# A change to a kernel

A Trainium2 kernel in raw Bass. Each change is traced through the code before it is run; then its result is given, and at the end why.

## The inputs

From the reference program:

~~~python
kernel_name = 'mk_seq_postln_d1_jaxref_r4_a786d5'
_drawn_inputs = setup_inputs
def setup_inputs(seed: int=0):
    np.random.seed(seed)
    _w = jnp.asarray
    def _L0_attn_setup():
        import jax, jax.numpy as jnp
        import numpy as np
        B, N, E, H = (2, 512, 256, 16)
        D = E // H
        LN_EPS = 1e-05
        key = jax.random.key(seed)
        k1, k2 = jax.random.split(key)
        x = jax.random.normal(k1, (B, N, E), dtype=jnp.float32)
        gamma = jnp.ones((E,), dtype=jnp.float32)
        beta = jnp.zeros((E,), dtype=jnp.float32)
        w_qkv = jax.random.normal(k2, (3 * E, E), dtype=jnp.float32) * E ** (-0.5)
        return {'x': x, 'gamma': gamma, 'beta': beta, 'w_qkv': w_qkv}
    _L0_attn_in = _L0_attn_setup()
    def _L0_ffn_setup():
        import jax, jax.numpy as jnp
        import numpy as np
        D_IN, D_HID = (256, 1024)
        def _ternary(key, shape):
            return jax.random.randint(key, shape, -1, 2).astype(jnp.float32)
        def _tlin(x, w, s):
            return jnp.einsum('bsi,oi->bso', x, w) * s
        key = jax.random.key(seed)
        ks = jax.random.split(key, 12)
        inv = lambda fan: 1.0 / np.sqrt(fan).astype(np.float32)
        return {'x': jax.random.normal(ks[0], (4, 512, D_IN), dtype=jnp.float32), 'w1_w': _ternary(ks[1], (D_HID, D_IN)), 'w1_s': jax.random.uniform(ks[2], (D_HID,), dtype=jnp.float32) * inv(D_IN), 'w2_w': _ternary(ks[3], (D_HID, D_IN)), 'w2_s': jax.random.uniform(ks[4], (D_HID,), dtype=jnp.float32) * inv(D_IN), 'h1_w': _ternary(ks[5], (D_HID, D_HID)), 'h1_s': jax.random.uniform(ks[6], (D_HID,), dtype=jnp.float32) * inv(D_HID), 'h2_w': _ternary(ks[7], (D_HID, D_HID)), 'h2_s': jax.random.uniform(ks[8], (D_HID,), dtype=jnp.float32) * inv(D_HID), 'w3_w': _ternary(ks[9], (D_IN, D_HID)), 'w3_s': jax.random.uniform(ks[10], (D_IN,), dtype=jnp.float32) * inv(D_HID)}
    _L0_ffn_in = _L0_ffn_setup()
    _d = {'L0_attn_x': _L0_attn_in['x'], 'L0_attn_gamma': _L0_attn_in['gamma'], 'L0_attn_beta': _L0_attn_in['beta'], 'L0_attn_w_qkv': _L0_attn_in['w_qkv'], 'L0_ffn_w1_w': _L0_ffn_in['w1_w'], 'L0_ffn_w1_s': _L0_ffn_in['w1_s'], 'L0_ffn_w2_w': _L0_ffn_in['w2_w'], 'L0_ffn_w2_s': _L0_ffn_in['w2_s'], 'L0_ffn_h1_w': _L0_ffn_in['h1_w'], 'L0_ffn_h1_s': _L0_ffn_in['h1_s'], 'L0_ffn_h2_w': _L0_ffn_in['h2_w'], 'L0_ffn_h2_s': _L0_ffn_in['h2_s'], 'L0_ffn_w3_w': _L0_ffn_in['w3_w'], 'L0_ffn_w3_s': _L0_ffn_in['w3_s']}
    _x0 = _d['L0_attn_x']
    _d['L0_attn_x'] = jax.random.normal(jax.random.fold_in(jax.random.key(seed), 1), (1, 4096, 256), dtype=_x0.dtype)
    del _x0
    return _d
def setup_inputs(seed=0):
    import zlib
    import numpy as np
    out = dict(_drawn_inputs(seed))
    spreads = {'L0_attn_gamma': (1.0, 0.2), 'L0_attn_beta': (0.0, 0.1)}
    factors = {'L0_ffn_w1_w': 8.0,
     'L0_ffn_w1_s': 8.0,
     'L0_ffn_w2_w': 8.0,
     'L0_ffn_w2_s': 8.0,
     'L0_ffn_h1_w': 8.0,
     'L0_ffn_h1_s': 8.0,
     'L0_ffn_h2_w': 8.0,
     'L0_ffn_h2_s': 8.0,
     'L0_ffn_w3_w': 8.0,
     'L0_ffn_w3_s': 8.0}
    for name, (base, spread) in spreads.items():
        noise = np.random.default_rng([zlib.crc32(name.encode()), seed]).standard_normal(out[name].shape)
        drawn = base * np.exp(spread * noise) if base else spread * noise
        out[name] = jnp.asarray(drawn.astype(out[name].dtype))
    for name, factor in factors.items():
        out[name] = (out[name] * factor).astype(out[name].dtype)
    return out
~~~

## The kernel

This version passes the check below. Parts that the changes do not touch are left out, as marked.

~~~python
import concourse.bass as bass
from concourse import mybir
from contextlib import ExitStack
fp32 = mybir.dt.float32
fp32r = mybir.dt.float32r
bf16 = mybir.dt.bfloat16
int32 = mybir.dt.int32
ALU = mybir.AluOpType
ACT = mybir.ActivationFunctionType
AX = mybir.AxisListType
S, E, H, FF = 4096, 256, 16, 1024
D = E // H
P = 128
EC, FC = E // P, FF // P
QB = 512
NJ = S // QB
TI = QB // P
G, GH = 4, 4
GE = GH * D
LOW_BITS = 12
WC = 2048
EPS = 1e-5
MASK = -1e30
VW = 32
ROWS = 4 * D
MROW = P - 2
NST, NMX, NPB = 3, 3, 2
AV_AFTER = 3
NQ = 4
def tiles_of(j):
    return TI * (j + 1)
TBASE = [sum(tiles_of(i) for i in range(j)) for j in range(NJ + 1)]
NT = TBASE[NJ]
def max_unit(j, n):
    h, rest = divmod(n, TI * (j + 1))
    i, c = divmod(rest, j + 1)
    return h, i, c, QB if c < j else P * (i + 1)
NEXT = NJ
def units_of(J):
    return GH * TI * (J % NJ + 1)
class Plan:
    def __init__(self, steps, preps, maxima, lead):
        self.steps, self.preps, self.maxima = steps, preps, maxima
        self.prep_at = {at: J for J, at in preps.items() if at}
        self.base = {J: sum(units_of(i) for i in maxima if i < J) for J in maxima}
        ahead = [(J, n) for J in maxima for n in range(units_of(J))]
        self.units, at = {}, 0
        for j in steps:
            T = tiles_of(j)
            goal = min(len(ahead), sum(1 for J, _ in ahead if J <= j + 1) + lead[j])
            first = NEXT_MAX_AT if j == NJ - 1 else 0
            begin, stop = at, T - 2 if T > 4 else T
            for t in range(T):
                upto = begin + (goal - begin) * max(0, min(t + 1, stop) - first) // (stop - first)
                self.units[j, t] = ahead[at:upto]
                at = upto
        self.rest = ahead[at:]
        self.misc = [(kind, J) for J in preps if not preps[J] for kind in ("qk", "v")]
        if not steps:
            self.misc += [("max", J) for J in maxima]
        for j in steps:
            for t in range(tiles_of(j)):
                if t == 0 and j > 0:
                    self.misc.append(("acc", j - 1))
                if (j, t) in self.prep_at:
                    self.misc += [("qk", self.prep_at[j, t]), ("v", self.prep_at[j, t])]
                self.misc += [("max", J) for J, n in self.units[j, t] if n == units_of(J) - 1]
        if steps:
            self.misc.append(("acc", NJ - 1))
    def prep_count(self, J):
        return 1 + list(self.preps).index(J)
    def max_count(self, J):
        return 1 + self.maxima.index(J)
    def stages(self, j, t):
        return self.prep_at.get((j, t)), self.units[j, t]
LEAD = [0, 8, 12, 16, 20, 24, 0, 0]
NEXT_MAX_AT = 14
WITHIN = {J: (J - 2, 1) for J in range(2, NJ)}
START = Plan([], {NEXT: None, NEXT + 1: None}, [NEXT], LEAD)
GROUP = Plan(range(NJ), {**WITHIN, NEXT: (NJ - 1, 6), NEXT + 1: (NJ - 1, 10)}, list(range(1, NEXT + 1)), LEAD)
LAST = Plan(range(NJ), WITHIN, list(range(1, NJ)), LEAD)
def block_kernel(nc, x, gamma, beta, wqkv, w1, s1, w2, s2, h1w, h1s, h2w, h2s, w3, s3, out):
    with ExitStack() as ctx:
        def sb(name, shape, dt=fp32):
            return ctx.enter_context(nc.sbuf_tensor(name, shape, dt))
        xres = sb("xres", [P, S // P, E])
        ident = sb("ident", [P, P])
        eps = sb("eps", [P, 1])
        low_bits = sb("low_bits", [1, 1], int32)
        banks = [ctx.enter_context(nc.psum_tensor(f"bank{i}", [P, 512], fp32)) for i in range(8)]
        with ExitStack() as own:
            def sba(name, shape, dt=fp32):
                return own.enter_context(nc.sbuf_tensor(name, shape, dt))
            xnT = sba("xnT", [P, EC, S])
            KS = sba("KS", [P, GH, S], fp32r)
            QS = sba("QS", [P, NQ, GH, QB], fp32r)
            V = sba("V", [P, S // P, GH, VW])
            qscale = sba("qscale", [P, 1])
            mask = sba("mask", [P, P], bf16)
            ident16 = sba("ident16", [P, P], bf16)
            normalise(nc, x, gamma, beta, xres, ident, eps, xnT, KS, QS, V, qscale, mask, ident16, banks)
            attend(nc, wqkv, xres, ident, xnT, KS, QS, V, qscale, mask, ident16, banks,
                   (w1, w2, h1w, h2w, w3), low_bits)
        inexact = nc.values_load(low_bits[0:1, 0:1], min_val=0, max_val=2 ** LOW_BITS - 1)
# ... lines 105 to 110 left out
def clear(nc, sems):
    for s in sems:
        nc.gpsimd.sem_clear(s)
    nc.all_engine_barrier()
def normalise(nc, x, gamma, beta, xres, ident, eps, xnT, KS, QS, V, qscale, mask, ident16, banks):
    with ExitStack() as ctx:
        def sem(name):
            return ctx.enter_context(nc.semaphore(name))
        def sb(name, shape, dt=fp32):
            return ctx.enter_context(nc.sbuf_tensor(name, shape, dt))
# ... lines 121 to 137 left out
        block = ctx.enter_context(nc.Block())
        @block.sync
        def _(sp):
            sp.dma_start(gb[:, 0, :], gamma).then_inc(const_load, 16)
            sp.dma_start(gb[:, 1, :], beta).then_inc(const_load, 16)
            for c in range(NJ):
                sp.dma_start(xres[:, TI * c:TI * (c + 1), :],
                             x[0, QB * c:QB * (c + 1), :].rearrange("(t p) e -> p t e", p=P)).then_inc(x_load[c], 16)
        @block.gpsimd
        def _(pool):
            pool.memset(ident[:, :], 0.0).then_inc(zeroed, 1)
            pool.memset(mask[:, :], 0.0).then_inc(zeroed, 1)
            pool.memset(eps[:, :], EPS).then_inc(consts, 1)
            pool.memset(qscale[:, :], float(D) ** -0.5).then_inc(zeroed, 1)
            pool.wait_ge(zeroed, 3)
            pool.affine_select(out=ident[:, :], in_=ident[:, :], compare_op=ALU.not_equal, fill=1.0, base=0,
                               pattern=[[-1, P]], channel_multiplier=1).then_inc(consts, 1)
            pool.affine_select(out=mask[:, :], in_=mask[:, :], compare_op=ALU.is_ge, fill=MASK, base=0,
                               pattern=[[-1, P]], channel_multiplier=1).then_inc(consts, 1)
            pool.affine_select(out=qscale[:, :], in_=qscale[:, :], compare_op=ALU.is_gt, fill=1.0, base=GE,
                               pattern=[[0, 1]], channel_multiplier=-1).then_inc(consts, 1)
            pool.memset(V[:, :, :, :], 0.0).then_inc(zeroed, 1)
            pool.wait_ge(zeroed, 4)
            pool.memset(V[:, :, :, D:D + 1], 1.0).then_inc(consts, 1)
            pool.wait_ge(consts, 5)
            pool.memset(KS[ROWS:P, :, :].bitcast(fp32), 0.0).then_inc(zeroed, 1)
            pool.wait_ge(zeroed, 5)
            pool.memset(QS[ROWS:P, :, :, :].bitcast(fp32), 0.0).then_inc(zeroed, 1)
            pool.wait_ge(zeroed, 6)
            low = KS[P - 32:P, :, :]
            pool.affine_select(out=low, in_=low.bitcast(fp32), compare_op=ALU.is_gt, fill=1.0, base=MROW - (P - 32),
                               pattern=[[0, GH], [0, S]], channel_multiplier=-1).then_inc(consts, 1)
        @block.scalar
        def _(act):
            act.wait_ge(const_load, 32)
            def deviation(c):
                act.wait_ge(stat_done, 2 * TI * (c + 1))
                act.activation(std[:, :, :], mv[:, :, 1:2], ACT.Sqrt, bias=eps[:, :]).then_inc(std_done, 1)
            act.wait_ge(consts, 1)
            deviation(0)
            for c in range(NJ):
                if c < NJ - 1:
                    deviation(c + 1)
                for f in range(EC):
                    act.wait_ge(xnt_ready, EC * c + f + 1)
                    act.activation(xnT[:, f, QB * c:QB * (c + 1)], banks[(EC * c + f) % 4][:, :], ACT.Identity,
                                   scale=gb[:, 0, f:f + 1], bias=gb[:, 1, f:f + 1]).then_inc(xnt_done, 1)
        @block.vector
        def _(dve):
            for c in range(NJ):
                base = 2 * TI * c
                dve.wait_ge(x_load[c], 16)
                for i in range(TI):
                    dve.bn_stats(stats[:, i, :], xres[:, TI * c + i, :]).then_inc(stat_done, 1)
                dve.wait_ge(stat_done, base + TI)
                for i in range(TI):
                    dve.bn_aggr(mv[:, i, :], stats[:, i, :]).then_inc(stat_done, 1)
                dve.wait_ge(std_done, c + 1)
                dve.reciprocal(rstd[:, :, :], std[:, :, :]).then_inc(rstd_done, 1)
                dve.wait_ge(rstd_done, c + 1)
                if c >= 2:
                    dve.wait_ge(xnt_ready, EC * (c - 1))
                for i in range(TI):
                    dve.tensor_scalar(xn[:, c % 2, i, :], xres[:, TI * c + i, :], mv[:, i, 0:1], rstd[:, i, :],
                                      ALU.subtract, ALU.mult).then_inc(xn_done, 1)
            dve.wait_ge(consts, 2)
            dve.tensor_copy(ident16[:, :], ident[:, :]).then_inc(cast_done, 1)
        @block.tensor
        def _(pe):
            pe.wait_ge(consts, 2)
            for c in range(NJ):
                pe.wait_ge(xn_done, TI * (c + 1))
                for f in range(EC):
                    n = EC * c + f
                    if n >= 4:
                        pe.wait_ge(xnt_done, n - 3)
                    for i in range(TI):
                        last = pe.transpose(banks[n % 4][:, P * i:P * (i + 1)],
                                            xn[:, c % 2, i, P * f:P * (f + 1)], ident[:, :])
                    last.then_inc(xnt_ready, 1)
def attend(nc, wqkv, xres, ident, xnT, KS, QS, V, qscale, mask, ident16, banks, ff_weights, low_bits):
    with ExitStack() as ctx:
        sems = []
        def sem(name):
            sems.append(ctx.enter_context(nc.semaphore(name)))
            return sems[-1]
        def sb(name, shape, dt=fp32):
            return ctx.enter_context(nc.sbuf_tensor(name, shape, dt))
        PR = sb("PR", [P, NPB, GH, QB])
        wg = sb("wg", [P, EC, 3 * GE])
        qk_hi = sb("qk_hi", [P, QB], fp32r)
        qk_lo = sb("qk_lo", [P, QB], fp32r)
        acc_sb = sb("acc_sb", [P, QB])
        pm = sb("pm", [P, GH * TI, NJ])
        rowmax = sb("rowmax", [P, GH * TI])
        mneg = sb("mneg", [P, 2, GH * TI], fp32r)
        mrow = sb("mrow", [2 * GH * TI, P], fp32r)
        recip = sb("recip", [P, TI, GH, 1])
        attn = sb("attn", [P, TI, GH, D])
        low_row = sb("low_row", [1, P])
        low_part = sb("low_part", [P, 1])
# ... lines 239 to 241 left out
        ST, MX, ACC, MISC = banks[0:NST], banks[NST:NST + NMX], banks[6], banks[7]
# ... lines 243 to 249 left out
        mx_ready = sem("mx_ready")
        mx_done = sem("mx_done")
        rowmax_done = sem("rowmax_done")
        mneg_hi = sem("mneg_hi")
        mneg_done = sem("mneg_done")
        mt_ready = sem("mt_ready")
        mrow_done = sem("mrow_done")
        max_stacked = sem("max_stacked")
        st_ready = sem("st_ready")
        exp_done = sem("exp_done")
        masked = sem("masked")
        av_done = sem("av_done")
        acc_done = sem("acc_done")
        at_ready = sem("at_ready")
        recip_done = sem("recip_done")
        attn_done = sem("attn_done")
        res_done = sem("res_done")
        first_chunk = sem("first_chunk")
        chunk_load = [sem(f"chunk_load{i}") for i in range(2)]
        or_done = sem("or_done")
        row_load = sem("row_load")
        def st_count(j, t, h):
            return GH * (TBASE[j] + t) + h + 1
        def st_bank(j, t, h):
            return ST[(st_count(j, t, h) - 1) % NST]
        def tile_count(j, t):
            return TBASE[j] + t + 1
        def weight_chunks():
            for w in ff_weights:
                r = WC // w.shape[1]
                for at in range(0, w.shape[0], P * r):
                    yield w[at:at + P * r, :].rearrange("(p r) f -> p (r f)", r=r).bitcast(int32)
        n_chunks = len(list(weight_chunks()))
        def program(g, plan):
            block = ctx_g.enter_context(nc.Block())
            @block.sync
            def _(sp):
                def load_weights():
                    if NJ - 1 in plan.preps:
                        sp.wait_ge(v_ready, plan.prep_count(NJ - 1))
                    sp.dma_start(wg[:, :, :], wqkv[bass.ds(g + 1, 1), :, :].rearrange("o p (c f) -> p (o c) f", c=EC))\
                      .then_inc(wg_load, 16)
                def stack(j, part, rows_q, rows_k):
                    for r in rows_q:
                        for h in range(GH):
                            sp.dma_start(QS[r * D:(r + 1) * D, j % NQ, h, :].bitcast(fp32),
                                         part[h * D:(h + 1) * D, :].bitcast(fp32)).then_inc(stacked, 16)
                    for r in rows_k:
                        for h in range(GH):
                            sp.dma_start(KS[r * D:(r + 1) * D, h, QB * j:QB * (j + 1)].bitcast(fp32),
                                         part[GE + h * D:GE + (h + 1) * D, :].bitcast(fp32)).then_inc(stacked, 16)
                def stack_block(J):
                    sp.wait_ge(hi_done, plan.prep_count(J))
                    stack(J % NJ, qk_hi, (0, 2), (0, 1))
                    sp.wait_ge(lo_done, plan.prep_count(J))
                    stack(J % NJ, qk_lo, (1, 3), (2, 3))
                def stack_max(J):
                    j = J % NJ
                    sp.wait_ge(mrow_done, plan.max_count(J))
                    for part in range(2):
                        sp.dma_start(QS[MROW + part:MROW + part + 1, j % NQ, :, :].bitcast(fp32),
                                     mrow[part * GH * TI:(part + 1) * GH * TI, :].bitcast(fp32)).then_inc(max_stacked, 16)
                if not plan.steps:
                    load_weights()
                    for J in plan.preps:
                        stack_block(J)
                    for J in plan.maxima:
                        stack_max(J)
                for j in plan.steps:
                    for t in range(tiles_of(j)):
                        if (j, t) == (NJ - 2, 0) and NEXT in plan.preps:
                            load_weights()
                        prepared, units = plan.stages(j, t)
                        if prepared:
                            stack_block(prepared)
                        for J, n in units:
                            if n == units_of(J) - 1:
                                stack_max(J)
                if plan is LAST:
                    sp.wait_ge(v_ready, plan.prep_count(NJ - 1))
                    for n, chunk in enumerate(weight_chunks()):
                        if n == 0:
                            sp.dma_start(ored, chunk).then_inc(first_chunk, 16)
                            continue
                        if n >= 3:
                            sp.wait_ge(or_done, n - 2)
                        sp.dma_start(chunks[n % 2], chunk).then_inc(chunk_load[n % 2], 16)
                    sp.wait_ge(or_done, n_chunks + 2)
                    sp.dma_start(low_row[:, :], low_part[:, :]).then_inc(row_load, 16)
                if NEXT in plan.preps:
                    sp.wait_ge(wg_load, 16)
                sp.wait_ge(stacked, 16 * 32 * len(plan.preps))
                sp.wait_ge(max_stacked, 32 * len(plan.maxima))
            @block.gpsimd
            def _(pool):
                for j in plan.steps:
                    for i in range(TI):
                        t = TI * j + i
                        pool.wait_ge(exp_done, st_count(j, t, GH - 1))
                        diag = PR[:, t % NPB, :, P * i:P * (i + 1)]
                        pool.affine_select(out=diag, in_=diag, compare_op=ALU.is_ge, fill=0.0, base=0,
                                           pattern=[[0, GH], [1, P]], channel_multiplier=-1).then_inc(masked, 1)
            @block.scalar
            def _(act):
                def prepare(J):
                    j, count = J % NJ, plan.prep_count(J)
                    act.wait_ge(qk_ready, count)
                    if count > 1:
                        act.wait_ge(stacked, 16 * 32 * (count - 1))
                    act.activation(qk_hi[:, :], MISC[:, :], ACT.Copy, scale=qscale[:, :]).then_inc(hi_done, 1)
                    act.wait_ge(v_ready, count)
                    act.activation(V[:, TI * j:TI * (j + 1), :, 0:D],
                                   MISC[:, 0:TI * GE].rearrange("p (i h d) -> p i h d", i=TI, h=GH),
                                   ACT.Copy).then_inc(v_done, 1)
                def copy_max(J):
                    count = plan.max_count(J)
                    act.wait_ge(mt_ready, count)
                    if count > 1:
                        act.wait_ge(max_stacked, 32 * (count - 1))
                    act.activation(mrow[:, :], MISC[0:2 * GH * TI, 0:P], ACT.Copy).then_inc(mrow_done, 1)
                def copy_acc(j):
                    act.wait_ge(av_done, tile_count(j, tiles_of(j) - 1))
                    if j >= 1:
                        act.wait_ge(at_ready, j)
                    act.activation(acc_sb[:, :], ACC[:, :], ACT.Copy).then_inc(acc_done, 1)
                if not plan.steps:
                    for J in plan.preps:
                        prepare(J)
                    for J in plan.maxima:
                        copy_max(J)
                for j in plan.steps:
                    for t in range(tiles_of(j)):
                        prepared, units = plan.stages(j, t)
                        off = max(0, P * (t - TI * j))
                        for h in range(GH):
                            act.wait_ge(st_ready, st_count(j, t, h))
                            if h == 0 and tile_count(j, t) > NPB:
                                act.wait_ge(av_done, tile_count(j, t) - NPB)
                            act.activation(PR[:, t % NPB, h, off:QB], st_bank(j, t, h)[:, off:QB], ACT.Exp)\
                               .then_inc(exp_done, 1)
                        if prepared:
                            prepare(prepared)
                        for J, n in units:
                            if n == units_of(J) - 1:
                                copy_max(J)
                    copy_acc(j)
            @block.vector
            def _(dve):
                def split(J):
                    count = plan.prep_count(J)
                    dve.wait_ge(hi_done, count)
                    if count > 1:
                        dve.wait_ge(stacked, 16 * 32 * (count - 1))
                    dve.scalar_tensor_tensor(out=qk_lo[:, :], in0=MISC[:, :], scalar=qscale[:, :],
                                             in1=qk_hi[:, :].bitcast(fp32), op0=ALU.mult, op1=ALU.subtract)\
                       .then_inc(lo_done, 1)
                def maximum(J, n):
                    h, i, c, width = max_unit(J % NJ, n)
                    v = plan.base[J] + n
                    dve.wait_ge(mx_ready, v + 1)
                    dve.reduce_max(pm[:, h * TI + i, c:c + 1], MX[v % NMX][:, 0:width], AX.X).then_inc(mx_done, 1)
                def row_maximum(J):
                    j, count = J % NJ, plan.max_count(J)
                    dve.wait_ge(mx_done, plan.base[J] + units_of(J))
                    dve.tensor_reduce(rowmax[:, :], pm[:, :, 0:j + 1], axis=AX.X, op=ALU.max).then_inc(rowmax_done, 1)
                    dve.wait_ge(rowmax_done, count)
                    if count > 1:
                        dve.wait_ge(mt_ready, count - 1)
                    dve.tensor_scalar(mneg[:, 0, :], rowmax[:, :], -1.0, None, ALU.mult).then_inc(mneg_hi, 1)
                    dve.wait_ge(mneg_hi, count)
                    dve.scalar_tensor_tensor(out=mneg[:, 1, :], in0=rowmax[:, :], scalar=-1.0,
                                             in1=mneg[:, 0, :].bitcast(fp32), op0=ALU.mult, op1=ALU.subtract)\
                       .then_inc(mneg_done, 1)
                def attention_out(j):
                    dve.wait_ge(at_ready, j + 1)
                    sums = MISC[:, :].rearrange("p (i h w) -> p i h w", i=TI, h=GH)
                    dve.reciprocal(recip[:, :, :, :], sums[:, :, :, D:D + 1]).then_inc(recip_done, 1)
                    dve.wait_ge(recip_done, j + 1)
                    dve.tensor_tensor(attn[:, :, :, :], sums[:, :, :, 0:D],
                                      recip[:, :, :, :].broadcast_to([P, TI, GH, D]), ALU.mult).then_inc(attn_done, 1)
                    dve.wait_ge(attn_done, j + 1)
                    own = xres[:, TI * j:TI * (j + 1), bass.ds(g * GE, GE)]
                    dve.tensor_tensor(own, own, attn[:, :, :, :].rearrange("p i h d -> p i (h d)"), ALU.add)\
                       .then_inc(res_done, 1)
                def test_weights():
# ... lines 435 to 440 left out
                    dve.wait_ge(or_done, n_chunks - 1)
                    dve.tensor_scalar(ored, ored, 2 ** LOW_BITS - 1, None, ALU.bitwise_and).then_inc(or_done, 1)
                    dve.wait_ge(or_done, n_chunks)
                    dve.tensor_reduce(low_max[:, :], ored, axis=AX.X, op=ALU.max).then_inc(or_done, 1)
                    dve.wait_ge(or_done, n_chunks + 1)
                    dve.tensor_copy(low_part[:, :], low_max[:, :]).then_inc(or_done, 1)
                    dve.wait_ge(row_load, 16)
                    dve.tensor_reduce(low_bits[:, :], low_row[:, :], axis=AX.X, op=ALU.max).then_inc(or_done, 1)
                    dve.wait_ge(or_done, n_chunks + 3)
                if not plan.steps:
                    for J in plan.preps:
                        split(J)
                    for J, n in plan.rest:
                        maximum(J, n)
                    for J in plan.maxima:
                        row_maximum(J)
                for j in plan.steps:
                    for t in range(tiles_of(j)):
                        prepared, units = plan.stages(j, t)
                        for J, n in units:
                            maximum(J, n)
                            if n == units_of(J) - 1:
                                row_maximum(J)
                        if t == 0 and j > 0:
                            attention_out(j - 1)
                        if prepared:
                            split(prepared)
                if plan is LAST:
                    test_weights()
                if plan.steps:
                    attention_out(NJ - 1)
            @block.tensor
            def _(pe):
                def misc_free(kind, j):
                    at = plan.misc.index((kind, j))
                    if at == 0:
                        return
                    kind, j = plan.misc[at - 1]
                    if kind == "qk":
                        pe.wait_ge(lo_done, plan.prep_count(j))
# ... lines 481 to 486 left out
                def project(J):
                    j = J % NJ
                    if J == NEXT:
                        pe.wait_ge(wg_load, 16)
                    misc_free("qk", J)
                    for c in range(EC):
                        last = pe.matmul(MISC[:, :], wg[:, c, 0:2 * GE], xnT[:, c, QB * j:QB * (j + 1)],
                                         start=(c == 0), stop=(c == EC - 1))
                    last.then_inc(qk_ready, 1)
                    misc_free("v", J)
                    for i in range(TI):
                        at = QB * j + P * i
                        for c in range(EC):
                            last = pe.matmul(MISC[:, GE * i:GE * (i + 1)], xnT[:, c, at:at + P],
                                             wg[:, c, 2 * GE:3 * GE], start=(c == 0), stop=(c == EC - 1))
                    last.then_inc(v_ready, 1)
                def maximum(J, n):
                    j = J % NJ
                    h, i, c, width = max_unit(j, n)
                    v = plan.base[J] + n
                    if n == 0 and J in plan.preps:
                        pe.wait_ge(stacked, 16 * 32 * plan.prep_count(J))
                    if v >= NMX:
                        pe.wait_ge(mx_done, v - NMX + 1)
                    diagonal = c == j
                    last = pe.matmul(MX[v % NMX][:, 0:width], QS[0:MROW, j % NQ, h, P * i:P * (i + 1)],
                                     KS[0:MROW, h, QB * c:QB * c + width], start=True, stop=not diagonal)
                    if diagonal:
                        last = pe.matmul(MX[v % NMX][:, width - P:width], ident16[:, :], mask[:, :],
                                         start=False, stop=True)
                    last.then_inc(mx_ready, 1)
                def transpose_max(J):
                    misc_free("max", J)
                    pe.wait_ge(mneg_done, plan.max_count(J))
                    pe.transpose(MISC[0:2 * GH * TI, 0:P], mneg[:, :, :].rearrange("p a n -> p (a n)").bitcast(fp32),
                                 ident[:, :]).then_inc(mt_ready, 1)
                def score(j, t, h):
                    off = max(0, P * (t - TI * j))
                    if t == 0 and h == 0 and j in plan.maxima:
                        pe.wait_ge(max_stacked, 32 * plan.max_count(j))
                    if st_count(j, t, h) > NST:
                        pe.wait_ge(exp_done, st_count(j, t, h) - NST)
                    pe.matmul(st_bank(j, t, h)[:, off:QB], KS[:, h, P * t:P * (t + 1)], QS[:, j % NQ, h, off:QB],
                              start=True, stop=True).then_inc(st_ready, 1)
                def product(j, t):
                    off = max(0, P * (t - TI * j))
                    if t == 0:
                        if j >= 1:
                            pe.wait_ge(acc_done, j)
                        if j in plan.preps:
                            pe.wait_ge(v_done, plan.prep_count(j))
                    if t >= TI * j:
                        pe.wait_ge(masked, t + 1)
                    pe.wait_ge(exp_done, st_count(j, t, GH - 1))
                    for h in range(GH):
                        last = pe.matmul(ACC[VW * h:VW * (h + 1), off:QB], V[:, t, h, :], PR[:, t % NPB, h, off:QB],
                                         start=(t == 0), stop=(t == tiles_of(j) - 1))
                    last.then_inc(av_done, 1)
                def transpose_acc(j):
                    misc_free("acc", j)
                    pe.wait_ge(acc_done, j + 1)
                    for i in range(TI):
                        last = pe.transpose(MISC[:, P * i:P * (i + 1)], acc_sb[:, P * i:P * (i + 1)], ident[:, :])
                    last.then_inc(at_ready, 1)
                if not plan.steps:
                    for J in plan.preps:
                        project(J)
                    for J, n in plan.rest:
                        maximum(J, n)
                    for J in plan.maxima:
                        transpose_max(J)
                for j in plan.steps:
                    for t in range(tiles_of(j)):
                        prepared, units = plan.stages(j, t)
                        for h in range(GH):
                            score(j, t, h)
                            for J, n in units[len(units) * h // GH:len(units) * (h + 1) // GH]:
                                maximum(J, n)
                            if h == AV_AFTER and t > 0:
                                product(j, t - 1)
                        if t == 0 and j > 0:
                            transpose_acc(j - 1)
                        if prepared:
                            project(prepared)
                        for J, n in units:
                            if n == units_of(J) - 1:
                                transpose_max(J)
                    product(j, tiles_of(j) - 1)
                if plan.steps:
                    transpose_acc(NJ - 1)
        with ExitStack() as ctx_g:
            program(-1, START)
        clear(nc, sems)
        with nc.Fori(0, G - 1) as g:
            with ExitStack() as ctx_g:
                program(g, GROUP)
            clear(nc, sems)
        with ExitStack() as ctx_g:
            program(G - 1, LAST)
def feed_forward_exact(nc, w1, s1, w2, s2, h1w, h1s, h2w, h2s, w3, s3, out, xres, ident, eps, banks):
    with ExitStack() as ctx:
        sems = []
        def sem(name, kept=False):
            s = ctx.enter_context(nc.semaphore("e_" + name))
            if not kept:
                sems.append(s)
            return s
        def sb(name, shape, dt=fp32):
            return ctx.enter_context(nc.sbuf_tensor("e_" + name, shape, dt))
        NB = 4
        NR, NTMP = 6, 4
        RING, TB = banks[0:NR], banks[6:8]
        UNITS = 3 * FC
        NS = 2 * TI
        NY = 3 * TI
# ... lines 602 to 607 left out
        s3_sb = sb("s3_sb", [P, E])
        x1T = sb("x1T", [P, 2, EC, QB], fp32r)
        hid = sb("hid", [P, 2, 2, FC, QB], fp32r)
        tmp = sb("tmp", [P, NTMP, QB])
        y = sb("y", [P, TI, E])
        stats = sb("stats", [P, TI, 6])
# ... lines 614 to 619 left out
        yrstd = sb("y_rstd_sb", [P, TI, 1])
        w_load = [sem(f"w_load{i}", kept=True) for i in range(5)]
        s_load = sem("s_load", kept=True)
        x1_stat = sem("x1_stat")
# ... lines 624 to 646 left out
        def program(b):
            block = ctx_b.enter_context(nc.Block())
            @block.sync
            def _(sp):
                for T in range(NB):
                    sp.wait_ge(o_done, T + 1)
                    sp.dma_start(out_v[bass.ds(NB * b + T, 1), :, :, :].rearrange("o p t e -> p (o t) e"),
                                 y[:, :, :]).then_inc(stored, 16)
                sp.wait_ge(stored, 16 * NB)
            @block.gpsimd
            def _(pool):
                pool.wait_ge(stored, 16 * NB)
            @block.scalar
            def _(act):
                def std_x1(T):
                    act.wait_ge(x1_stat, NS * (T + 1))
                    act.activation(std[:, :, :], mv[:, :, 1:2], ACT.Sqrt, bias=eps[:, :]).then_inc(x1_std, 1)
                def std_y(T):
                    act.wait_ge(y_stat, NY * (T + 1))
                    act.activation(ystd[:, :, :], ymv[:, :, 1:2], ACT.Sqrt, bias=eps[:, :]).then_inc(y_std, 1)
                def copy_x1T(T):
                    for f in range(EC):
                        act.wait_ge(x1t_ready, EC * T + f + 1)
                        act.activation(x1T[:, 0, f, :], TB[f][:, :], ACT.Copy).then_inc(x1t_hi, 1)
                def gated_hi(T, o):
                    act.wait_ge(glu_done, FC * T + o + 1)
                    act.activation(hid[:, T % 2, 0, o, :], tmp[:, unit(T, o) % NTMP, :], ACT.Copy).then_inc(hi_done, 1)
                def tmp_free(u):
                    if u >= NTMP:
                        act.wait_ge(parts_done, u - NTMP + 1)
                std_x1(0)
                copy_x1T(0)
                for T in range(NB):
                    for o in range(FC):
                        act.wait_ge(glu_ready, FC * T + o + 1)
                        tmp_free(unit(T, o))
                        act.activation(tmp[:, unit(T, o) % NTMP, :], RING[2 * (o % 3)][:, :], ACT.Silu,
                                       scale=s_sb[:, 0, o:o + 1]).then_inc(silu_done, 1)
                        if o > 0:
                            gated_hi(T, o - 1)
                    gated_hi(T, FC - 1)
                    for n in range(2 * FC):
                        u = unit(T, FC + n)
                        act.wait_ge(hid_ready, 2 * FC * T + n + 1)
                        tmp_free(u)
                        act.activation(tmp[:, u % NTMP, :], RING[(4 + n) % NR][:, :], ACT.Gelu,
                                       scale=s_sb[:, 2 + n // FC, n % FC:n % FC + 1]).then_inc(gelu_done, 1)
                        if n == 4:
                            if T > 0:
                                std_y(T - 1)
                            if T < NB - 1:
                                std_x1(T + 1)
                    if T < NB - 1:
                        copy_x1T(T + 1)
                std_y(NB - 1)
# ... lines 702 to 843 left out
        with ExitStack() as ctx_l:
            block = ctx_l.enter_context(nc.Block())
            @block.sync
            def _(sp):
                for v, s in enumerate((s1, s2, h1s, h2s)):
                    sp.dma_start(s_sb[:, v, :], s).then_inc(s_load, 16)
                sp.dma_start(s3_sb[:, :], s3.rearrange("(o e) -> o e", o=1).broadcast_to([P, E])).then_inc(s_load, 16)
                sp.wait_ge(s_load, 16 * 5)
            @block.gpsimd
            def _(pool):
                for n, (dst, src) in enumerate(((w1_sb, w1), (w2_sb, w2), (h1_sb, h1w), (h2_sb, h2w), (w3_sb, w3))):
                    pool.dma_start(dst[:, :, :], src.rearrange("(c p) f -> p c f", p=P)).then_inc(w_load[n], 16)
                for n in range(5):
                    pool.wait_ge(w_load[n], 16)
        out_v = out.rearrange("o (b t p) e -> b p (o t) e", p=P, t=TI)
        with nc.Fori(0, NJ // NB) as b:
# ... lines 860 to 862 left out
def feed_forward(nc, w1, s1, w2, s2, h1w, h1s, h2w, h2s, w3, s3, out, xres, ident, eps, banks):
    with ExitStack() as ctx:
        sems = []
        def sem(name, kept=False):
            s = ctx.enter_context(nc.semaphore(name))
            if not kept:
                sems.append(s)
            return s
        def sb(name, shape, dt=fp32):
            return ctx.enter_context(nc.sbuf_tensor(name, shape, dt))
# ... lines 873 to 893 left out
        NR = 6
        RING, TB = banks[0:NR], banks[6:8]
        NS, NY = 2 * TI, 3 * TI
# ... lines 897 to 919 left out
            def _(sp):
                for T in range(2):
                    sp.wait_ge(o_done, T + 1)
                    sp.dma_start(out_v[bass.ds(2 * b + T, 1), :, :, :].rearrange("o p t e -> p (o t) e"),
                                 o_sb[:, T, :, :]).then_inc(stored, 16)
                sp.wait_ge(stored, 32)
            @block.scalar
            def _(act):
                def copy_x1T(T):
                    for f in range(EC):
                        act.wait_ge(x1t_ready, EC * T + f + 1)
                        act.activation(x1T[:, T, f, :], TB[f][:, :], ACT.Copy).then_inc(x1t_done, 1)
                def std_x1(T):
                    act.wait_ge(x1_stat, NS * (T + 1))
                    act.activation(std[:, :, :], mv[:, :, 1:2], ACT.Sqrt, bias=eps[:, :]).then_inc(x1_std, 1)
                def std_y(T):
                    act.wait_ge(y_stat, NY * (T + 1))
                    act.activation(ystd[:, :, :], ymv[:, :, 1:2], ACT.Sqrt, bias=eps[:, :]).then_inc(y_std, 1)
                std_x1(0)
                copy_x1T(0)
                for T in range(2):
                    for o in range(FC):
                        n = FC * T + o
                        act.wait_ge(glu_ready, n + 1)
                        if n >= 2:
                            act.wait_ge(glu_done, n - 1)
                        act.activation(gate[:, n % 2, :], RING[2 * (o % 3)][:, :], ACT.Silu,
                                       scale=s_sb[:, 0, o:o + 1]).then_inc(silu_done, 1)
                    if T == 0:
                        std_x1(1)
                    else:
                        std_y(0)
                    for layer in range(2):
                        for o in range(FC):
                            n = FC * layer + o
                            act.wait_ge(hid_ready, 2 * FC * T + n + 1)
                            if T == 1 and layer == 1 and o == 0:
                                act.wait_ge(y_ready, TI)
                            act.activation(hid[:, layer + 1, o, :], RING[(4 + n) % NR][:, :], ACT.Gelu,
                                           scale=s_sb[:, 2 + layer, o:o + 1]).then_inc(gelu_done, 1)
                    if T == 0:
                        copy_x1T(1)
                    else:
                        std_y(1)
# ... lines 964 to 1063 left out
            def _(sp):
                for v, s in enumerate((s1, s2, h1s, h2s)):
                    sp.dma_start(s_sb[:, v, :], s).then_inc(s_load, 16)
                sp.dma_start(s3_sb[:, :], s3.rearrange("(o e) -> o e", o=1).broadcast_to([P, E])).then_inc(s_load, 16)
                for n, (dst, src) in enumerate(((w1_sb, w1), (w2_sb, w2), (h1_sb, h1w), (h2_sb, h2w), (w3_sb, w3))):
                    sp.dma_start(dst[:, :, :], src.rearrange("(c p) f -> p c f", p=P)).then_inc(w_load[n], 16)
                sp.wait_ge(s_load, 16 * 5)
                for n in range(5):
                    sp.wait_ge(w_load[n], 16)
# ... lines 1073 to 1077 left out
_OUTS = [((1, S, E), "float32")]
def kernel(**inputs):
# ... lines 1080 to 1085 left out
    def by_chunk(v):
        return _np.asarray(v).reshape(-1, P).T
# ... lines 1088 to 1098 left out
    for name, a in laid.items():
        a = _np.ascontiguousarray(a)
        arrays[f"in_{name}_dram"] = a
        args.append(nc.dram_tensor(f"in_{name}_dram", a.shape, _mybir.dt.from_np(a.dtype), kind="ExternalInput").ap())
    for i, (shape, dtype) in enumerate(_OUTS):
        args.append(nc.dram_tensor(f"out_{i}_dram", shape, _mybir.dt.from_np(_np.dtype(dtype)), kind="ExternalOutput").ap())
# ... lines 1105 to 1108 left out
~~~

## The check

Each version is built for the chip and then run in the instruction-level simulator with its race detector on. The run must end, and the outputs must be finite and agree with the reference within bounds. A version can fail by a data race, a semaphore race, a deadlock, NaN or inf, wrong values, a read of memory that it has not written, or a refusal by the build. The simulator fills memory that was never written with NaN and refuses most reads of bytes that still belong to an earlier tile.

## Change 1, to the kernel above

~~~diff
--- before.py
+++ after.py
@@ -49,7 +49,7 @@
             T = tiles_of(j)
             goal = min(len(ahead), sum(1 for J, _ in ahead if J <= j + 1) + lead[j])
             first = NEXT_MAX_AT if j == NJ - 1 else 0
-            begin, stop = at, T - 2 if T > 4 else T
+            begin, stop = at, T if lead[j] else T - 2
             for t in range(T):
                 upto = begin + (goal - begin) * max(0, min(t + 1, stop) - first) // (stop - first)
                 self.units[j, t] = ahead[at:upto]
@@ -60,7 +60,7 @@
             self.misc += [("max", J) for J in maxima]
         for j in steps:
             for t in range(tiles_of(j)):
-                if t == 0 and j > 0:
+                if t == ACC_AT and j > 0:
                     self.misc.append(("acc", j - 1))
                 if (j, t) in self.prep_at:
                     self.misc += [("qk", self.prep_at[j, t]), ("v", self.prep_at[j, t])]
@@ -73,12 +73,13 @@
         return 1 + self.maxima.index(J)
     def stages(self, j, t):
         return self.prep_at.get((j, t)), self.units[j, t]
-LEAD = [0, 8, 12, 16, 20, 24, 0, 0]
-NEXT_MAX_AT = 14
-WITHIN = {J: (J - 2, 1) for J in range(2, NJ)}
-START = Plan([], {NEXT: None, NEXT + 1: None}, [NEXT], LEAD)
-GROUP = Plan(range(NJ), {**WITHIN, NEXT: (NJ - 1, 6), NEXT + 1: (NJ - 1, 10)}, list(range(1, NEXT + 1)), LEAD)
-LAST = Plan(range(NJ), WITHIN, list(range(1, NJ)), LEAD)
+ACC_AT = 1
+LEAD = [20, 10, 8, 8, 8, 8, 0, GH * TI * 3]
+NEXT_MAX_AT = 11
+WITHIN = {J: (J - 2, 2) for J in range(2, NJ)}
+START = Plan([], {NEXT: None, NEXT + 1: None}, [NEXT, NEXT + 1], LEAD)
+GROUP = Plan(range(NJ), {**WITHIN, NEXT: (NJ - 1, 5), NEXT + 1: (NJ - 1, 9)}, list(range(2, NEXT + 2)), LEAD)
+LAST = Plan(range(NJ), WITHIN, list(range(2, NJ)), LEAD)
 def block_kernel(nc, x, gamma, beta, wqkv, w1, s1, w2, s2, h1w, h1s, h2w, h2s, w3, s3, out):
     with ExitStack() as ctx:
         def sb(name, shape, dt=fp32):
@@ -257,7 +258,6 @@
         max_stacked = sem("max_stacked")
         st_ready = sem("st_ready")
         exp_done = sem("exp_done")
-        masked = sem("masked")
         av_done = sem("av_done")
         acc_done = sem("acc_done")
         at_ready = sem("at_ready")
@@ -270,8 +270,14 @@
         row_load = sem("row_load")
         def st_count(j, t, h):
             return GH * (TBASE[j] + t) + h + 1
+        before_last = GH * TBASE[NJ - 1]
+        ST_LAST = [ST[(before_last + s) % NST] for s in range(NST)] + [MX[0]]
         def st_bank(j, t, h):
-            return ST[(st_count(j, t, h) - 1) % NST]
+            n = st_count(j, t, h) - 1
+            return ST_LAST[(n - before_last) % len(ST_LAST)] if j == NJ - 1 else ST[n % NST]
+        def mx_bank(plan, J, n):
+            v = plan.base[J] + n
+            return MX[1 + v % (NMX - 1)] if plan.steps and J >= NEXT else MX[v % NMX]
         def tile_count(j, t):
             return TBASE[j] + t + 1
         def weight_chunks():
@@ -340,15 +346,6 @@
                     sp.wait_ge(wg_load, 16)
                 sp.wait_ge(stacked, 16 * 32 * len(plan.preps))
                 sp.wait_ge(max_stacked, 32 * len(plan.maxima))
-            @block.gpsimd
-            def _(pool):
-                for j in plan.steps:
-                    for i in range(TI):
-                        t = TI * j + i
-                        pool.wait_ge(exp_done, st_count(j, t, GH - 1))
-                        diag = PR[:, t % NPB, :, P * i:P * (i + 1)]
-                        pool.affine_select(out=diag, in_=diag, compare_op=ALU.is_ge, fill=0.0, base=0,
-                                           pattern=[[0, GH], [1, P]], channel_multiplier=-1).then_inc(masked, 1)
             @block.scalar
             def _(act):
                 def prepare(J):
@@ -389,10 +386,13 @@
                                .then_inc(exp_done, 1)
                         if prepared:
                             prepare(prepared)
+                        if t == 0 and j > 0:
+                            copy_acc(j - 1)
                         for J, n in units:
                             if n == units_of(J) - 1:
                                 copy_max(J)
-                    copy_acc(j)
+                if plan.steps:
+                    copy_acc(NJ - 1)
             @block.vector
             def _(dve):
                 def split(J):
@@ -407,7 +407,8 @@
                     h, i, c, width = max_unit(J % NJ, n)
                     v = plan.base[J] + n
                     dve.wait_ge(mx_ready, v + 1)
-                    dve.reduce_max(pm[:, h * TI + i, c:c + 1], MX[v % NMX][:, 0:width], AX.X).then_inc(mx_done, 1)
+                    dve.reduce_max(pm[:, h * TI + i, c:c + 1], mx_bank(plan, J, n)[:, 0:width], AX.X)\
+                       .then_inc(mx_done, 1)
                 def row_maximum(J):
                     j, count = J % NJ, plan.max_count(J)
                     dve.wait_ge(mx_done, plan.base[J] + units_of(J))
@@ -452,8 +453,8 @@
                         split(J)
                     for J, n in plan.rest:
                         maximum(J, n)
-                    for J in plan.maxima:
-                        row_maximum(J)
+                        if n == units_of(J) - 1:
+                            row_maximum(J)
                 for j in plan.steps:
                     for t in range(tiles_of(j)):
                         prepared, units = plan.stages(j, t)
@@ -461,7 +462,7 @@
                             maximum(J, n)
                             if n == units_of(J) - 1:
                                 row_maximum(J)
-                        if t == 0 and j > 0:
+                        if t == ACC_AT and j > 0:
                             attention_out(j - 1)
                         if prepared:
                             split(prepared)
@@ -506,13 +507,16 @@
                     v = plan.base[J] + n
                     if n == 0 and J in plan.preps:
                         pe.wait_ge(stacked, 16 * 32 * plan.prep_count(J))
-                    if v >= NMX:
+                    if plan.steps and J >= NEXT:
+                        pe.wait_ge(mx_done, v if n == 0 and J == NEXT else v - NMX + 2)
+                    elif v >= NMX:
                         pe.wait_ge(mx_done, v - NMX + 1)
                     diagonal = c == j
-                    last = pe.matmul(MX[v % NMX][:, 0:width], QS[0:MROW, j % NQ, h, P * i:P * (i + 1)],
+                    bank = mx_bank(plan, J, n)
+                    last = pe.matmul(bank[:, 0:width], QS[0:MROW, j % NQ, h, P * i:P * (i + 1)],
                                      KS[0:MROW, h, QB * c:QB * c + width], start=True, stop=not diagonal)
                     if diagonal:
-                        last = pe.matmul(MX[v % NMX][:, width - P:width], ident16[:, :], mask[:, :],
+                        last = pe.matmul(bank[:, width - P:width], ident16[:, :], mask[:, :],
                                          start=False, stop=True)
                     last.then_inc(mx_ready, 1)
                 def transpose_max(J):
@@ -524,10 +528,20 @@
                     off = max(0, P * (t - TI * j))
                     if t == 0 and h == 0 and j in plan.maxima:
                         pe.wait_ge(max_stacked, 32 * plan.max_count(j))
-                    if st_count(j, t, h) > NST:
-                        pe.wait_ge(exp_done, st_count(j, t, h) - NST)
-                    pe.matmul(st_bank(j, t, h)[:, off:QB], KS[:, h, P * t:P * (t + 1)], QS[:, j % NQ, h, off:QB],
-                              start=True, stop=True).then_inc(st_ready, 1)
+                    count = st_count(j, t, h)
+                    if count == before_last + NST + 1:
+                        pe.wait_ge(mx_done, plan.base[NJ - 1] + units_of(NJ - 1))
+                    elif count > before_last + NST:
+                        pe.wait_ge(exp_done, count - NST - 1)
+                    elif count > NST:
+                        pe.wait_ge(exp_done, count - NST)
+                    diagonal = t >= TI * j
+                    last = pe.matmul(st_bank(j, t, h)[:, off:QB], KS[:, h, P * t:P * (t + 1)],
+                                     QS[:, j % NQ, h, off:QB], start=True, stop=not diagonal)
+                    if diagonal:
+                        last = pe.matmul(st_bank(j, t, h)[:, off:off + P], mask[:, :], ident16[:, :],
+                                         start=False, stop=True)
+                    last.then_inc(st_ready, 1)
                 def product(j, t):
                     off = max(0, P * (t - TI * j))
                     if t == 0:
@@ -535,8 +549,6 @@
                             pe.wait_ge(acc_done, j)
                         if j in plan.preps:
                             pe.wait_ge(v_done, plan.prep_count(j))
-                    if t >= TI * j:
-                        pe.wait_ge(masked, t + 1)
                     pe.wait_ge(exp_done, st_count(j, t, GH - 1))
                     for h in range(GH):
                         last = pe.matmul(ACC[VW * h:VW * (h + 1), off:QB], V[:, t, h, :], PR[:, t % NPB, h, off:QB],
@@ -553,8 +565,9 @@
                         project(J)
                     for J, n in plan.rest:
                         maximum(J, n)
-                    for J in plan.maxima:
-                        transpose_max(J)
+                        if n == units_of(J) - 1:
+                            transpose_max(J)
+                last_tile = None
                 for j in plan.steps:
                     for t in range(tiles_of(j)):
                         prepared, units = plan.stages(j, t)
@@ -562,17 +575,18 @@
                             score(j, t, h)
                             for J, n in units[len(units) * h // GH:len(units) * (h + 1) // GH]:
                                 maximum(J, n)
-                            if h == AV_AFTER and t > 0:
-                                product(j, t - 1)
-                        if t == 0 and j > 0:
+                            if h == AV_AFTER and last_tile:
+                                product(*last_tile)
+                        last_tile = j, t
+                        if t == ACC_AT and j > 0:
                             transpose_acc(j - 1)
                         if prepared:
                             project(prepared)
                         for J, n in units:
                             if n == units_of(J) - 1:
                                 transpose_max(J)
-                    product(j, tiles_of(j) - 1)
                 if plan.steps:
+                    product(*last_tile)
                     transpose_acc(NJ - 1)
         with ExitStack() as ctx_g:
             program(-1, START)
~~~

### Trace

1. The diff in order.
 - `stop` in `Plan.__init__` becomes `T if lead[j] else T - 2`. This alters which maximum units fall at each `(j, t)`.
 - The `acc` entry of `misc` (bank 7) moves to `t == ACC_AT`, with `ACC_AT = 1`.
 - `LEAD`, `NEXT_MAX_AT`, `WITHIN`, `START`, `GROUP` and `LAST` change. Preps move to `(J - 2, 2)`. START computes maxima 8 and 9, GROUP computes 2 to 9, and LAST computes 2 to 7.
 - `masked` and the Pool block that masked `PR` go away.
 - `ST_LAST` lends `MX[0]` to the scores of j = 7. `mx_bank` keeps J >= 8 on `MX[1]` and `MX[2]` inside a plan with steps.
 - ACT: `copy_acc(j - 1)` moves after the Exps of `t == 0`.
 - DVE: `reduce_max` uses `mx_bank`. START's `row_maximum` is interleaved with its units. `attention_out` moves to t = 1.
 - PE: new waits in `maximum` and `score`, a mask matmul in `score`, `product` loses its `masked` wait and is carried across blocks by `last_tile`, and START's `transpose_max` is interleaved.

2. Names and construction. `ACC_AT` is set before the three plans are built, so `misc` can use it. `lead[j]` is nonzero for j = 0 to 5 and 7. For j = 6, T = 28 gives stop = 26. For j = 7, stop = 32 and first = 11, so the divisor is 21. No division by zero arises. The (7, 5) and (7, 9) preps exist because j = 7 has 32 tiles, and (0, 2) exists because j = 0 has 4.

3. START by hand. `maxima = [8, 9]` with bases 0 and 16, and `rest` holds 48 units. `plan.steps` is empty, so `mx_bank` gives `MX[v % 3]`, and PE waits `mx_done >= v - 2` from v = 3. For J = 8, n = 0 the wait is `stacked >= 512`; for J = 9 it is 1024. Both `project` calls precede these in PE's order. Does the interleaved `transpose_max(8)` block? It waits on `mneg_done >= 1`, which DVE supplies after unit 15, before DVE asks for unit 16. DVE's second `row_maximum` waits `mt_ready >= 1`, supplied by that transpose. ACT and SP take the two maxima in the same order. START can finish.

4. The mask matmul. `mask` keeps 0 where row >= column and MASK elsewhere. `pe.matmul(..., mask[:, :], ident16[:, :])` yields the transpose of `mask`, that is [k, q] with MASK where k > q, which is causal for scores laid out keys by queries. The output `off:off + P` is 128 columns inside columns that the first matmul just wrote with `start=True`. Both operands are bf16 in SBUF. The removed `masked` wait has no remaining waiter. In `product`, `exp_done` still gates the read of `PR`.

5. Units at j = 0 in GROUP. `ahead` starts with the 48 units of J = 2, since maxima start at 2. `goal = min(len(ahead), 0 + 20) = 20`, because no J in maxima is <= 1. `first = 0`, `begin = 0`, T = 4, and `lead[0]` = 20 makes `stop = 4`.
 - t = 0: upto = 20 * 1 // 4 = 5, so `units[0, 0]` is (2, 0) to (2, 4).
 - t = 1: upto = 10. t = 2: upto = 15. t = 3: upto = 20.
 Where is block 2 prepared? `WITHIN` gives `2: (0, 2)`, two tiles after its first unit is scheduled. Is there a guard that delays it?

6. PE in the first GROUP trip. At (0, 0), `score(0, 0, 0)` has count 1. It waits for nothing: 0 is not in maxima, and count > NST is false. The slice for h = 0 is `units[0 : 5 * 1 // 4]` = `units[0:1]`, so `maximum(2, 0)` comes next. In it, `if n == 0 and J in plan.preps` holds, because 2 is in `WITHIN`. `plan.prep_count(2)` is 1, so the line is `pe.wait_ge(stacked, 512)`.

7. Who can raise `stacked` to 512 within GROUP? Only SP's `stack`, reached through `stack_block(2)` at (0, 2). That starts with `sp.wait_ge(hi_done, 1)`. `hi_done` comes from ACT's `prepare(2)`, which first waits `qk_ready >= 1`. `qk_ready` is raised by `last.then_inc(qk_ready, 1)` in PE's `project(2)`, which PE issues at (0, 2), after the blocked wait. PE's sequencer reaches its waits in program order, and the page on TensorE says only LDWEIGHTS is pulled ahead, while matmuls stay in program order. The cycle is PE -> `stacked` -> SP -> `hi_done` -> ACT -> `qk_ready` -> PE.

8. Could a stale value from START satisfy the wait? START ends with `stacked` at 32 * 16 * 2 = 1024. But `clear(nc, sems)` runs between START and the loop, and `sem` appends every semaphore it makes to `sems`. The line that makes `stacked` is left out; the printed waits of SP, `wait_ge(stacked, 16 * 32 * len(plan.preps))`, count from zero per plan, which agrees with it being one of those cleared. The old values avoided this: `LEAD[0]` was 0 and j = 0 only took the units of J = 1, already prepared by START as block 9.

9. Does ACT help by another path? ACT also stalls sooner. After the Exp for h = 0 it waits `st_ready >= 2`, which needs PE's `score(0, 0, 1)`, behind the stuck wait. DVE waits `mx_ready >= 1`. Every engine is stopped.

10. The other leads. At j = 1, goal = 58 and T = 8: upto is 48 at t = 5 and 53 at t = 6, so J = 3 starts at t = 6, after its prep at (1, 2). At j = 7, units of J = 8 start at t = 11, after the prep at (7, 5). The misplaced start is confined to j = 0.

11. `ST_LAST` and `mx_bank`, briefly. At j = 7 the fourth score goes to `MX[0]` after `mx_done >= base[7] + units_of(7)`, which covers all earlier reads of that bank. Later scores wait for the Exp four counts back. J = 8 first waits for all `v` earlier reductions, then leaves one bank of slack. These close.

12. Weighing. START's printed code completes, and the mask, bank sharing and deferred product hold. In the first GROUP trip PE must wait for a stack of block 2 whose projection PE itself issues later. This holds on every schedule and comes before the first product. The forecast is a deadlock.

Verdict before the run: it deadlocks (chance of passing: 3 in 100).

### Result

The version deadlocked.

~~~text
DeadlockException: Deadlock detected!
simulate(): machine quiescent with 59 timeline(s) still parked — deadlock:
  core 0 I-1148: parked on SemWait { wait: SyncWait { sync_type: semaphore, id: 133, ant_name: Some("st_ready"), wait_mode: sem_ge_imm, wait_value: Some(2), wait_reg: None }, receive_overhead_ns: 8 }
  core 0 I-2527: parked on SemWait { wait: SyncWait { sync_type: semaphore, id: 125, ant_name: Some("mx_ready"), wait_mode: sem_ge_imm, wait_value: Some(1), wait_reg: None }, receive_overhead_ns: 7 }
[cut]
~~~

## Trying a fix

Steps 5 to 7 found it: the message's `st_ready` wait for 2 and `mx_ready` wait for 1 sit behind PE's `stacked` wait in `maximum(2, 0)`. The cut message does not show that wait. Block 0 must hold its lead units until the tile after `WITHIN[2]`.

~~~diff
--- before.py
+++ after.py
@@ -49,5 +49,5 @@
             T = tiles_of(j)
             goal = min(len(ahead), sum(1 for J, _ in ahead if J <= j + 1) + lead[j])
-            first = NEXT_MAX_AT if j == NJ - 1 else 0
+            first = NEXT_MAX_AT if j == NJ - 1 else 0 if j else WITHIN[2][1] + 1
             begin, stop = at, T if lead[j] else T - 2
             for t in range(T):
~~~

At j = 0, `first` is 3 and `stop` is 4, so all 20 units fall at t = 3, after every engine's part in the preparation of block 2 at (0, 2). The lead and later blocks' schedules stay, and the order of `misc` still matches PE. GROUP and LAST both gain this. The main risk is a hidden fault in bank lending, the deferred product or the left-out bank 7 waits; a recount finds none. Chance of passing: 86 in 100.

The patched version passed the check.

The run confirms that holding the 20 lead units until t = 3 removes the deadlock, and that no second fault shows in the simulator; the patched version was not run on a chip. It cures the fault and adds no wait. It gives up part of the change: tiles 0 to 2 of block 0 carry no maximum units, and tile 3 takes 5 after each score. Preparing block 2 before block 0 is another place to mend.

## Why change 1 failed

The rule is the code's: a wait cannot depend on work queued behind it on the same engine. The original kept the guard safe: `LEAD[0]` was 0, so j = 0 took only J = 1, which was not in `WITHIN` and had been prepared by START as block 9. A chip would hang too: the PE's waits stand in the same order, and the Trainium skill's page on TensorE pulls only LDWEIGHTS ahead, keeping matmuls in program order.

The trace in hindsight. Steps 5 to 7 decided it, and they hold. Step 8 rested on the left-out line that makes `stacked`, and said so; the park before a second score fits a cleared semaphore. The bank sharing of step 11 was not reached in the failing run, and of the mask matmuls of step 4 only the one in `score(0, 0, 0)` comes before the stuck wait. The patched version keeps both and passes in the simulator.

To carry over. When a schedule change lets an engine start work for a block earlier, find where the same engine issues the instruction that feeds that block's wait, directly or through other engines, and check that it comes first in every plan that has the wait.
